# Double-buffered second layer norm (xhat2, h2) with reordered Pool and TensorE schedules and a shared buffer for the attention weights and one-hots

A Trainium2 kernel in raw Bass, reviewed for correctness before it was run.

## The reference

~~~python
import numpy as np
import jax
import jax.numpy as jnp
def _softmax(x, axis=-1):
    return jax.nn.softmax(x, axis=axis)
def _gelu(x):
    return jax.nn.gelu(x, approximate=True)
def _silu(x):
    return jax.nn.silu(x)
def _sigmoid(x):
    return jax.nn.sigmoid(x)
def _layernorm(x, axis=-1, eps=1e-05):
    m = jnp.mean(x, axis=axis, keepdims=True)
    v = jnp.var(x, axis=axis, keepdims=True)
    return (x - m) / jnp.sqrt(v + eps)
def _scatter_add(tgt, idx, src, axis=0):
    return tgt.at[idx].add(src)
def _segment_sum(src, seg, n):
    return jax.ops.segment_sum(src, seg, n)
kernel_name = 'mk_adaln_d1_jaxref_r8_64adff'
def setup_inputs(seed: int=0):
    np.random.seed(seed)
    _w = jnp.asarray
    def _L0_attn_setup():
        import jax, jax.numpy as jnp
        import numpy as np
        BATCH, SEQ, D_MODEL, D_STATE = (4, 512, 256, 128)
        key = jax.random.key(seed)
        kx, kb, kc = jax.random.split(key, 3)
        x = jax.random.normal(kx, (BATCH, SEQ, D_MODEL), dtype=jnp.float32)
        B = jax.random.normal(kb, (D_STATE, D_MODEL), dtype=jnp.float32) * 0.01
        C = jax.random.normal(kc, (D_MODEL, D_STATE), dtype=jnp.float32) * 0.01
        D = jnp.zeros((D_MODEL,), dtype=jnp.float32)
        return {'x': x, 'B': B, 'C': C, 'D': D}
    _L0_attn_in = _L0_attn_setup()
    def _L0_ffn_setup():
        import jax, jax.numpy as jnp
        import numpy as np
        B, S, H, I, E = (2, 64, 256, 512, 8)
        JITTER_EPS = 0.01
        NEG_INF = float('-inf')
        def _route(logits):
            max1 = jnp.max(logits, axis=-1, keepdims=True)
            ind1 = jnp.argmax(logits, axis=-1, keepdims=True)
            factor1 = jnp.maximum(jnp.abs(logits), max1)
            mask1 = (max1 - logits) / factor1 > 2.0 * JITTER_EPS
            gates1 = jax.nn.softmax(jnp.where(mask1, NEG_INF, logits), axis=-1)
            mult1 = jnp.take_along_axis(gates1, ind1, axis=-1)
            sel1_onehot = jax.nn.one_hot(ind1[..., 0], E, dtype=jnp.bool_)
            masked_scores = jnp.where(sel1_onehot, NEG_INF, logits)
            max2 = jnp.max(masked_scores, axis=-1, keepdims=True)
            ind2 = jnp.argmax(masked_scores, axis=-1, keepdims=True)
            factor2 = jnp.maximum(jnp.abs(logits), max2)
            mask2 = (max2 - masked_scores) / factor2 > 2.0 * JITTER_EPS
            gates2 = jax.nn.softmax(jnp.where(mask2, NEG_INF, masked_scores), axis=-1)
            mult2 = jnp.take_along_axis(gates2, ind2, axis=-1)
            return (jnp.concatenate([mult1, mult2], axis=-1), jnp.concatenate([ind1, ind2], axis=-1))
        key = jax.random.key(seed)
        ks = jax.random.split(key, 5)
        std = 0.02
        return {'hidden_states': jax.random.normal(ks[0], (B, S, H), jnp.float32), 'gate_w': jax.random.normal(ks[1], (E, H), jnp.float32) * std, 'w1': jax.random.normal(ks[2], (E, I, H), jnp.float32) * std, 'w2': jax.random.normal(ks[3], (E, H, I), jnp.float32) * std, 'w3': jax.random.normal(ks[4], (E, I, H), jnp.float32) * std}
    _L0_ffn_in = _L0_ffn_setup()
    _L0_c = _w((lambda *s: np.random.randn(*s).astype(np.float32) * 0.05)(4, 256))
    _L0_wmod = _w((lambda *s: np.random.randn(*s).astype(np.float32) * 0.05)(256, 6 * 256) * 256 ** (-0.5))
    _d = {'L0_attn_x': _L0_attn_in['x'], 'L0_attn_B': _L0_attn_in['B'], 'L0_attn_C': _L0_attn_in['C'], 'L0_attn_D': _L0_attn_in['D'], 'L0_ffn_gate_w': _L0_ffn_in['gate_w'], 'L0_ffn_w1': _L0_ffn_in['w1'], 'L0_ffn_w2': _L0_ffn_in['w2'], 'L0_ffn_w3': _L0_ffn_in['w3'], 'L0_c': _L0_c, 'L0_wmod': _L0_wmod}
    _x0 = _d['L0_attn_x']
    _d['L0_attn_x'] = jax.random.normal(jax.random.fold_in(jax.random.key(seed), 1), (4, 512, 256), dtype=_x0.dtype)
    del _x0
    return _d
def reference(L0_attn_x, L0_attn_B, L0_attn_C, L0_attn_D, L0_ffn_gate_w, L0_ffn_w1, L0_ffn_w2, L0_ffn_w3, L0_c, L0_wmod):
    def _L0_attn_ref(x, B, C, D):
        import jax, jax.numpy as jnp
        import numpy as np
        BATCH, SEQ, D_MODEL, D_STATE = (4, 512, 256, 128)
        state = jnp.tanh(jnp.einsum('bsd,nd->bsn', x, B))
        return jnp.einsum('bsn,dn->bsd', state, C) + D * x
    def _L0_ffn_ref(hidden_states, gate_w, w1, w2, w3):
        import jax, jax.numpy as jnp
        import numpy as np
        B, S, H, I, E = (2, 64, 256, 512, 8)
        JITTER_EPS = 0.01
        NEG_INF = float('-inf')
        def _route(logits):
            max1 = jnp.max(logits, axis=-1, keepdims=True)
            ind1 = jnp.argmax(logits, axis=-1, keepdims=True)
            factor1 = jnp.maximum(jnp.abs(logits), max1)
            mask1 = (max1 - logits) / factor1 > 2.0 * JITTER_EPS
            gates1 = jax.nn.softmax(jnp.where(mask1, NEG_INF, logits), axis=-1)
            mult1 = jnp.take_along_axis(gates1, ind1, axis=-1)
            sel1_onehot = jax.nn.one_hot(ind1[..., 0], E, dtype=jnp.bool_)
            masked_scores = jnp.where(sel1_onehot, NEG_INF, logits)
            max2 = jnp.max(masked_scores, axis=-1, keepdims=True)
            ind2 = jnp.argmax(masked_scores, axis=-1, keepdims=True)
            factor2 = jnp.maximum(jnp.abs(logits), max2)
            mask2 = (max2 - masked_scores) / factor2 > 2.0 * JITTER_EPS
            gates2 = jax.nn.softmax(jnp.where(mask2, NEG_INF, masked_scores), axis=-1)
            mult2 = jnp.take_along_axis(gates2, ind2, axis=-1)
            return (jnp.concatenate([mult1, mult2], axis=-1), jnp.concatenate([ind1, ind2], axis=-1))
        b, s, h = hidden_states.shape
        x = hidden_states.reshape(-1, h)
        logits = x @ gate_w.T
        mult, sel = _route(logits)
        combine = jnp.einsum('tk,tke->te', mult, jax.nn.one_hot(sel, E, dtype=x.dtype))
        h1 = jnp.einsum('th,eih->eti', x, w1)
        h3 = jnp.einsum('th,eih->eti', x, w3)
        act = jax.nn.silu(h1) * h3
        y = jnp.einsum('eti,ehi->eth', act, w2)
        out = jnp.einsum('eth,te->th', y, combine)
        return out.reshape(b, s, h)
    x = L0_attn_x
    mod = (_silu(L0_c) @ L0_wmod).reshape(L0_c.shape[0], 6, 1, -1)
    sa, ca, ga, sb, cb, gb = (mod[:, 0], mod[:, 1], mod[:, 2], mod[:, 3], mod[:, 4], mod[:, 5])
    ga = (2 * (ga >= 0) - 1) * jnp.maximum(jnp.abs(ga), 0.25)
    gb = (2 * (gb >= 0) - 1) * jnp.maximum(jnp.abs(gb), 0.25)
    h = _layernorm(x, axis=-1) * (1 + ca) + sa
    x = x + ga * _L0_attn_ref(h, L0_attn_B, L0_attn_C, L0_attn_D)
    h = _layernorm(x, axis=-1) * (1 + cb) + sb
    x = x + gb * _L0_ffn_ref(h, L0_ffn_gate_w, L0_ffn_w1, L0_ffn_w2, L0_ffn_w3)
    return x
_drawn_inputs = setup_inputs
def setup_inputs(seed=0):
    import zlib
    import numpy as np
    out = dict(_drawn_inputs(seed))
    spreads = {'L0_attn_D': (0.0, 0.33)}
    factors = {'L0_attn_B': 8.0,
     'L0_attn_C': 8.0,
     'L0_ffn_gate_w': 7.78,
     'L0_ffn_w1': 6.834,
     'L0_ffn_w2': 6.755,
     'L0_ffn_w3': 6.755}
    for name, (base, spread) in spreads.items():
        noise = np.random.default_rng([zlib.crc32(name.encode()), seed]).standard_normal(out[name].shape)
        drawn = base * np.exp(spread * noise) if base else spread * noise
        out[name] = jnp.asarray(drawn.astype(out[name].dtype))
    for name, factor in factors.items():
        out[name] = (out[name] * factor).astype(out[name].dtype)
    return out
~~~

## The kernel before

This version passed the check below.

Parts that the change does not touch are left out, as marked.

~~~python
from contextlib import ExitStack
import concourse.bass as bass
from concourse import mybir
P = 128
BATCH, SEQ, D, NSTATE = 4, 512, 256, 128
E, I, TOPK = 8, 512, 2
TOKENS = BATCH * SEQ
TILES = TOKENS // P
PB = SEQ // P
KD = D // P
KI = I // P
SLOT_TILES = TOKENS * TOPK // P + E - 1
ALWAYS = TOKENS * TOPK // P + E // 2
W3 = KD * I
W2 = 2 * W3
WSTEP = W2 + KI * D
MROW = 3 * D
PIECES = 3
GROUPS = 4
ROWS = 4
EPS = 1e-5
JITTER2 = 0.02
FAR = -3.0e38
F32 = mybir.dt.float32
BF16 = mybir.dt.bfloat16
F16 = mybir.dt.float16
I32 = mybir.dt.int32
U32 = mybir.dt.uint32
ALU = mybir.AluOpType
ACT = mybir.ActivationFunctionType
AX_X = mybir.AxisListType.X
C_ID = 0
C_UP = C_ID + P
C_IOTA = C_UP + P
C_TOK = C_IOTA + P
C_TIE = C_TOK + 2 * TILES
C_TRASH = C_TIE + E
C_BEFORE = C_TRASH + 1
C_END = C_BEFORE + E * E
def build(nc, x_in, bT_in, c_in, dT_in, gw_in, w_in, cond_in, wmod_in, const_in, out):
    ctx = ExitStack()
    with ctx:
        def sb(name, cols, dt=F32):
            return ctx.enter_context(nc.sbuf_tensor(name, [P, cols], dt))
        def sem(name):
            return ctx.enter_context(nc.semaphore(name))
        h2_dram = nc.dram_tensor("h2_gb_rows", (TOKENS, 2 * D), F32, kind="Internal").ap()
        mod_dram = nc.dram_tensor("mod_rows", (BATCH, 3 * D), F32, kind="Internal").ap()
        w = sb("experts", E * WSTEP)
        x = sb("x", TILES * D)
        wmod = sb("wmod", 2 * KD * MROW)
        const = sb("const", C_END)
        bT = sb("bT", KD * NSTATE)
        c_nat = sb("c_nat", KD * NSTATE)
        dT = sb("dT", KD)
        gw = sb("gw", KD * E)
        cond = sb("cond", KD * BATCH)
        cond_silu = sb("cond_silu", KD * BATCH)
        WC = KD * BATCH
        mod_col = sb("mod_col", 5 * WC)
        gate_tmp = sb("gate_tmp", 2 * WC)
        ga_d = sb("ga_d", WC)
        mod_row = sb("mod_row", 2 * MROW)
        row_tmp = sb("row_tmp", 2 * D)
        mod_all = sb("mod_all", BATCH * 3 * D)
        c_ga = sb("c_ga", BATCH * D)
        diag = sb("diag", BATCH * D)
        stats = sb("stats", PB * 6)
        mean_var = sb("mean_var", PB * 2)
        var_eps = sb("var_eps", PB)
        rstd = sb("rstd", PB)
        stats2 = sb("stats2", PB * 6)
        mean_var2 = sb("mean_var2", PB * 2)
        var_eps2 = sb("var_eps2", PB)
        minus_mean2 = sb("minus_mean2", PB)
        rstd2 = sb("rstd2", PB)
        shift2 = sb("shift2", PB)
        minus_half = sb("minus_half", PB)
        work = sb("work", 4 * PB * D)
        xhat = work[:, 0:PB * D]
        xhat2 = work[:, PB * D:2 * PB * D]
        hT = work[:, 2 * PB * D:3 * PB * D]
        h2T = work[:, 3 * PB * D:4 * PB * D]
        c_scaled = xhat2
        stateT = sb("stateT", SEQ)
        h2 = sb("h2", PB * D)
        R = PB * E
        TE = TILES * E
        NP = TOPK * TILES
        logit = sb("logit", 2 * TE)
        logit_abs = sb("logit_abs", TE)
        top = sb("top", NP)
        tie = sb("tie", TE)
        tie_max = sb("tie_max", TILES)
        pick = sb("pick", 2 * TE)
        below = sb("below", 2 * TE)
        scale = sb("scale", TE)
        keep = sb("keep", 2 * TE)
        expo = sb("expo", 2 * TE)
        expo_sum = sb("expo_sum", NP)
        gate = sb("gate", NP)
        both = sb("both", TE, BF16)
        upper_b = sb("upper_b", P, BF16)
        ones_b = sb("ones_b", P, BF16)
        slot_of = sb("slot_of", TE)
        slot_pick = sb("slot_pick", 2 * TE)
        slot = sb("slot", NP)
        slot_i = sb("slot_i", NP, I32)
        lo_i = sb("lo_i", NP, I32)
        hi_i = sb("hi_i", NP, I32)
        lo_h = sb("lo_h", NP, F16)
        lo_hot = sb("lo_hot", NP * P, F16)
        cnt_i = sb("cnt_i", E, I32)
        tiles_i = sb("tiles_i", E, I32)
        tiles_of = sb("tiles_of", E)
        tiles_before = sb("tiles_before", E * E)
        first_slot = sb("first_slot", E)
        end_tile = sb("end_tile", E)
        hi_h = sb("hi_h", NP, F16)
        gate_hi = sb("gate_hi", NP, F16)
        gate_lo = sb("gate_lo", NP, F16)
        gate_rest = sb("gate_rest", NP)
        iota_h = sb("iota_h", P, F16)
        past = sb("past", SLOT_TILES * E)
        expert_f = sb("expert_f", SLOT_TILES)
        expert_off = sb("expert_off", SLOT_TILES, I32)
        load_need = sb("load_need", SLOT_TILES, I32)
        tiles_used = sb("tiles_used", 1, I32)
        warm_in = sb("warm_in", 512, BF16)
        HV = 3 * SLOT_TILES
        hi_hot = sb("hi_hot", NP * SLOT_TILES, F16)
        hi_val = wmod[:, :].bitcast(F16)[:, 0:NP * HV]
        slot_tab = sb("slot_tab", HV)
        slot_gate = sb("slot_gate", SLOT_TILES)
# ... lines 135 to 138 left out
        to_now = sb("to_now", 1, U32)
        rows = [work[:, 2 * n * D:2 * (n + 1) * D] for n in range(ROWS)]
        rest = work[:, 2 * ROWS * D:]
        rowsT = rest[:, 0:KD * P]
        y_gated = rest[:, KD * P:KD * P + D]
        silu = rest[:, 2 * D:2 * D + I]
        act_ = rest[:, 2 * D + I:2 * D + 2 * I]
        actT = rest[:, 2 * D + 2 * I:2 * D + 2 * I + KI * P]
        ident = const[:, C_ID:C_ID + P]
        bank = [ctx.enter_context(nc.psum_tensor(f"bank{n}", [P, 512], F32)) for n in range(8)]
        xhatT_ps = bank[0:2]
# ... lines 150 to 208 left out
        h2T_ps_ready = sem("h2T_psum_ready")
        h2T_ready = sem("h2T_ready")
        logits_ready = sem("logits_psum_ready")
        logits_out = sem("logits_copied")
        h2_stored = sem("h2_rows_stored")
        gb_stored = sem("gb_rows_stored")
        x1_stored = sem("x1_stored_to_output")
        both_ready = sem("both_choices_ready")
        dve_done = sem("vector_step_done")
# ... lines 218 to 242 left out
        UNROLL = 4
        LAST = ALWAYS - 1
        HEAD = 2 + (LAST - 2) % UNROLL
        assert UNROLL == ROWS and (LAST - HEAD) % UNROLL == 0
        MORE = range(ALWAYS, SLOT_TILES)
        def slots_used(engine):
            return engine.value_load(tiles_used[0:1, 0:1], min_val=0, max_val=SLOT_TILES)
        @block.sync
        def _(sp):
            def x_rows(ap, b, n):
                return ap[b * SEQ:(b + n) * SEQ, :].rearrange("(j p) d -> p j d", p=P)
            def tiles(t, b, n):
                return t[:, b * PB * D:(b + n) * PB * D].rearrange("p (j d) -> p j d", d=D)
            def load_piece(n):
                part = WSTEP // PIECES
                sp.dma_start(w[:, bass.ds(n * part, part)], w_in[:, bass.ds(n * part, part)]).then_inc(w_loaded, 16)
            half = KD * MROW
            sp.dma_start(cond[:, :], cond_in).then_inc(cond_loaded, 16)
            sp.dma_start(tiles(x, 0, 1), x_rows(x_in, 0, 1)).then_inc(x_first_loaded, 16)
            sp.dma_start(wmod[:, 0:half], wmod_in[:, 0:half]).then_inc(wmod_a_loaded, 16)
            sp.dma_start(const[:, :], const_in).then_inc(const_loaded, 16)
            sp.dma_start(c_nat[:, :], c_in).then_inc(small_loaded, 16)
            sp.dma_start(bT[:, :], bT_in).then_inc(small_loaded, 16)
            sp.dma_start(dT[:, :], dT_in).then_inc(small_loaded, 16)
            sp.dma_start(gw[:, :], gw_in).then_inc(small_loaded, 16)
            sp.dma_start(wmod[:, half:2 * half], wmod_in[:, half:2 * half]).then_inc(wmod_b_loaded, 16)
            sp.dma_start(tiles(x, 1, 1), x_rows(x_in, 1, 1)).then_inc(x_second_loaded, 16)
            sp.dma_start(tiles(x, 2, 2), x_rows(x_in, 2, 2)).then_inc(x_rest_loaded, 16)
            sp.wait_ge(modrow_done, 1)
            sp.dma_start(mod_dram, mod_row[0:BATCH, MROW:2 * MROW]).then_inc(mod_stored, 16)
            sp.wait_ge(mod_stored, 16)
            sp.dma_start(mod_all[:, :], mod_dram.rearrange("(a b) c -> a (b c)", a=1).to_broadcast((P, BATCH * MROW)))\
                .then_inc(mod_spread, 16)
            sp.wait_ge(mod_spread, 16)
            with sp.Fori(0, BATCH) as b:
                sp.dma_start(h2_dram[bass.ds(b * SEQ, SEQ), D:2 * D].rearrange("(j p) d -> p j d", p=P),
                             mod_all[:, bass.ds(b * MROW + 2 * D, D)].unsqueeze(1).to_broadcast((P, PB, D)))\
                    .then_inc(gb_stored, 16)
            load_piece(0)
            with sp.Fori(0, BATCH) as b:
                sp.wait_ge(x1_ready, 2 * b + 2)
                sp.dma_start(out[bass.ds(b * SEQ, SEQ), :].rearrange("(j p) d -> p j d", p=P),
                             x[:, bass.ds(b * (PB * D), PB * D)].rearrange("p (j d) -> p j d", d=D))\
                    .then_inc(x1_stored, 16)
                sp.wait_ge(h2_ready, b + 1)
                sp.dma_start(h2_dram[bass.ds(b * SEQ, SEQ), 0:D].rearrange("(j p) d -> p j d", p=P),
                             h2[:, :].rearrange("p (j d) -> p j d", d=D)).then_inc(h2_stored, 16)
            with sp.Fori(1, PIECES * E) as n:
                sp.wait_ge(w_loaded, 16 * n)
                load_piece(n)
        NG = NP // GROUPS
        CHOICE_PARTS = ((0, TILES - PB), (TILES - PB, TILES))
        def by_tile(ap, g):
            return ap[:, g * NG:(g + 1) * NG].unsqueeze(2).to_broadcast((P, NG, SLOT_TILES))
        def tile_hots(g):
            return hi_hot[:, g * NG * SLOT_TILES:(g + 1) * NG * SLOT_TILES].rearrange("p (n s) -> p n s", s=SLOT_TILES)
        def tile_values(g, m):
            vals = hi_val[:, g * NG * HV:(g + 1) * NG * HV].rearrange("p (n v) -> p n v", v=HV)
            return vals[:, :, m * SLOT_TILES:(m + 1) * SLOT_TILES]
        @block.gpsimd
        def _(pool):
            pool.memset(warm_in[:, :], 1.0).then_inc(warm_set, 1)
            pool.memset(minus_half[:, :], -0.5).then_inc(consts_set, 1)
            pool.memset(ones_b[:, :], 1.0).then_inc(consts_set, 1)
            pool.wait_ge(consts_set, 2)
            def power1(b):
                pool.wait_ge(var_ready, b + 1)
                pool.tensor_tensor(rstd[:, :], var_eps[:, :], minus_half[:, :], ALU.pow).then_inc(rstd_ready, 1)
            def power2(b):
                pool.wait_ge(var2_ready, b + 1)
                pool.tensor_tensor(rstd2[:, :], var_eps2[:, :], minus_half[:, :], ALU.pow).then_inc(rstd2_ready, 1)
                pool.wait_ge(rstd2_ready, b + 1)
                pool.tensor_tensor(shift2[:, :], minus_mean2[:, :], rstd2[:, :], ALU.mult).then_inc(shift2_ready, 1)
            def row(b, m):
                return mod_all[:, b * MROW + m * D:b * MROW + (m + 1) * D].unsqueeze(1).to_broadcast((P, PB, D))
            h2_tiles = h2[:, :].rearrange("p (j d) -> p j d", d=D)
            def scale_h2(b):
                pool.wait_ge(xhat2_ready, PB * (b + 1))
                if b:
                    pool.wait_ge(h2_stored, 16 * b)
                pool.tensor_tensor(h2_tiles, xhat2.rearrange("p (j d) -> p j d", d=D), row(b, 1), ALU.mult)\
                    .then_inc(h2_scaled, 1)
            def shift_h2(b):
                pool.wait_ge(h2_scaled, b + 1)
                pool.tensor_tensor(h2_tiles, h2_tiles, row(b, 0), ALU.add).then_inc(h2_ready, 1)
            power1(0)
            power1(1)
            power1(2)
            power2(0)
            pool.wait_ge(mod_spread, 16)
            for b in range(1, BATCH):
                if b + 2 < BATCH:
                    power1(b + 2)
                scale_h2(b - 1)
                power2(b)
                shift_h2(b - 1)
            scale_h2(BATCH - 1)
            shift_h2(BATCH - 1)
            for g in range(GROUPS):
                pool.wait_ge(hots_ready, g + 1)
                for m, val in enumerate((gate_hi, gate_lo)):
                    pool.tensor_tensor(tile_values(g, m + 1), tile_hots(g), by_tile(val, g), ALU.mult)\
                        .then_inc(gate_vals_ready, 1)
            copies = pool.alloc_register("index_copies")
            def copy_index(now, table, s, count):
                pool.tensor_copy(now, table[:, bass.ds(s, 1)]).then_inc(idx_ready, 1)
                if count is None:
                    pool.reg_add(copies, copies, 1)
                    count = copies
                pool.wait_ge(gb_stored, 16 * BATCH)
                pool.wait_ge(idx_ready, count)
            def fetch(s, h, count=None):
                copy_index(from_now[:, h:h + 1], row_from, s, count)
                pool.indirect_dma_start(rows[h], None, h2_dram,
                                        bass.IndirectOffsetOnAxis(ap=from_now[:, h:h + 1], axis=0))\
                    .then_inc(rows_loaded[h], 16)
            def add_back(s, count=None):
                pool.wait_ge(y_gated_ready, s + 1)
                copy_index(to_now[:, :], row_to, s, count)
                pool.indirect_dma_start(out, bass.IndirectOffsetOnAxis(ap=to_now[:, :], axis=0), y_gated,
                                        None, compute_op=ALU.add).then_inc(y_added, 16)
            pool.wait_ge(from_ready, 1)
            pool.wait_ge(h2_stored, 16 * BATCH)
            pool.wait_ge(x1_stored, 16 * BATCH)
            fetch(0, 0, 1)
            fetch(1, 1, 2)
# ... lines 369 to 377 left out
            pool.reg_mov(copies, done)
            with pool.Fori(0, (LAST - HEAD) // UNROLL - 1) as r:
                s0 = r * UNROLL + HEAD
                for u in range(UNROLL):
# ... lines 382 to 386 left out
            def finish(s_now, last, copies_made):
                for s in range(s_now, last + 2):
                    if s + 2 <= last and last == LAST:
                        fetch(s + 2, (s + 2) % ROWS, copies_made + 1)
                        copies_made += 1
# ... lines 392 to 394 left out
                pool.wait_ge(y_added, 16 * (last + 1))
                return copies_made
            used = slots_used(pool)
            done = finish(s0, LAST, done)
            with pool.If(used > ALWAYS):
                for s in MORE:
                    fetch(s, s % ROWS, done + 1)
                    done += 1
                finish(ALWAYS + 1, SLOT_TILES - 1, done)
        @block.scalar
        def _(act):
            act.wait_ge(cond_loaded, 16)
            act.activation(cond_silu[:, :], cond[:, :], ACT.Silu).then_inc(cond_done, 1)
            def modulate(b):
                for k in range(KD):
                    act.wait_ge(xhatT_ready, KD * b + k + 1)
                    act.activation(hT[:, k * SEQ:(k + 1) * SEQ], xhatT_ps[k][:, :], ACT.Identity,
                                   bias=mod_col[:, k * BATCH + b:k * BATCH + b + 1],
                                   scale=mod_col[:, WC + k * BATCH + b:WC + k * BATCH + b + 1]).then_inc(hT_ready, 1)
            def state(b):
                act.wait_ge(state_ps_ready, b + 1)
                act.activation(stateT[:, :], state_ps[:, :], ACT.Tanh).then_inc(state_ready, 1)
            def normalize2(b):
                act.wait_ge(shift2_ready, b + 1)
                for q in range(PB):
                    act.activation(xhat2[:, q * D:(q + 1) * D], x[:, (b * PB + q) * D:(b * PB + q + 1) * D], ACT.Identity,
                                   bias=shift2[:, q:q + 1], scale=rstd2[:, q:q + 1]).then_inc(xhat2_ready, 1)
            def modulate2(b):
                for k in range(KD):
                    act.wait_ge(h2T_ps_ready, b + 1)
                    act.activation(h2T[:, k * SEQ:(k + 1) * SEQ], h2T_ps[k][:, :], ACT.Identity,
                                   bias=mod_col[:, 3 * WC + k * BATCH + b:3 * WC + k * BATCH + b + 1],
                                   scale=mod_col[:, 4 * WC + k * BATCH + b:4 * WC + k * BATCH + b + 1]).then_inc(h2T_ready, 1)
            act.wait_ge(row_a_ready, 1)
            act.activation(mod_row[0:BATCH, 2 * D:3 * D], row_a_ps[1][0:BATCH, 0:D], ACT.Copy).then_inc(row_a_done, 1)
            act.wait_ge(modcol_done, 1)
            modulate(0)
            def diagonals(b):
                for k in range(KD):
                    last = act.activation(diag[:, b * D + k * P:b * D + (k + 1) * P], ident, ACT.Copy,
                                          scale=ga_d[:, k * BATCH + b:k * BATCH + b + 1])
                last.then_inc(diag_ready, 1)
            def copy_c_ga(n):
                act.wait_ge(c_ga_ps_ready, n + 1)
                act.activation(c_ga[:, n * 512:(n + 1) * 512], c_ga_ps[n][:, :], ACT.Copy).then_inc(c_ga_ready, 1)
            act.wait_ge(const_loaded, 16)
            act.wait_ge(ga_d_ready, 1)
            diagonals(0)
            copy_c_ga(0)
            state(0)
            copy_c_ga(1)
            for b in range(1, BATCH):
                diagonals(b)
            for b in range(BATCH):
                if b + 1 < BATCH:
                    act.wait_ge(attn_ready, 2 * (b + 1))
                    modulate(b + 1)
                    state(b + 1)
                if b == 1:
                    act.wait_ge(modcol_done, 2)
                if b >= 2:
                    act.wait_ge(logits_ready, b - 1)
                if b >= 1:
                    modulate2(b - 1)
                    act.wait_ge(h2_scaled, b)
                normalize2(b)
            act.wait_ge(logits_ready, BATCH - 1)
            modulate2(BATCH - 1)
            for n, (j0, j1) in enumerate(CHOICE_PARTS):
                for c in range(TOPK):
                    cols = slice(c * TE + j0 * E, c * TE + j1 * E)
                    act.wait_ge(below_ready, TOPK * n + c + 1)
                    act.activation(expo[:, cols], below[:, cols], ACT.Exp, scale=-1.0).then_inc(expo_ready, 1)
            for g in range(GROUPS):
                act.wait_ge(hots_ready, g + 1)
                for n in range(NG):
                    act.activation(tile_values(g, 0)[:, n, :], tile_hots(g)[:, n, :], ACT.Copy,
                                   scale=const[:, C_TOK + g * NG + n:C_TOK + g * NG + n + 1]).then_inc(tok_vals_ready, 1)
            act.activation(cond_silu[:, :], cond[:, :], ACT.Silu)
            def copy_rowsT(s):
# ... lines 475 to 486 left out
            for s in range(HEAD):
                tile(s)
            with act.Fori(0, (LAST - HEAD) // UNROLL) as r:
                s0 = r * UNROLL + HEAD
                for u in range(UNROLL):
                    tile(s0 + u)
            tile(LAST, False)
            with act.If(used > ALWAYS):
                copy_rowsT(ALWAYS)
                for s in MORE:
                    tile(s, s + 1 < SLOT_TILES)
        @block.tensor
        def _(pe):
            def transpose_xhat(b):
                pe.wait_ge(xhat_ready, b + 1)
                for k in range(KD):
                    for q in range(PB):
                        last = pe.transpose(xhatT_ps[k][:, q * P:(q + 1) * P],
                                            xhat[:, q * D + k * P:q * D + (k + 1) * P], ident)
                    last.then_inc(xhatT_ready, 1)
            def mod_rows(ps, half):
                for n, (col, width) in enumerate(((0, 512), (512, 256))):
                    for k in range(KD):
                        c0 = (half * KD + k) * MROW + col
                        last = pe.matmul(ps[n][0:BATCH, 0:width], cond_silu[:, k * BATCH:(k + 1) * BATCH],
                                         wmod[:, c0:c0 + width], start=(k == 0), stop=(k == KD - 1))
                return last
            def mod_columns(ps, ms):
                for n, m in enumerate(ms):
                    for c in range(KD):
                        last = pe.matmul(ps[:, n * WC + c * BATCH:n * WC + (c + 1) * BATCH],
                                         mod_row[0:BATCH, m * D + c * P:m * D + (c + 1) * P], ident[0:BATCH, 0:BATCH],
                                         start=True, stop=True)
                return last
            def keep_warm(n):
                for _ in range(n):
                    pe.matmul(warm_ps[:, :], warm_in[:, 0:P], warm_in[:, :], start=True, stop=True)
            def state_in(b):
                for k in range(KD):
                    pe.wait_ge(hT_ready, KD * b + k + 1)
                    last = pe.matmul(state_ps[:, :], bT[:, k * NSTATE:(k + 1) * NSTATE], hT[:, k * SEQ:(k + 1) * SEQ],
                                     start=(k == 0), stop=(k == KD - 1))
                last.then_inc(state_ps_ready, 1)
            def attn(b):
# ... lines 531 to 533 left out
                for q in range(PB):
                    o = attn_ps[q // 2]
                    c0 = (q % 2) * D
                    pe.matmul(o[:, c0:c0 + D], stateT[:, q * P:(q + 1) * P], c_ga[:, b * D:(b + 1) * D],
                              start=True, stop=False)
                    for k in range(KD):
                        last = pe.matmul(o[:, c0 + k * P:c0 + (k + 1) * P], hT[:, k * SEQ + q * P:k * SEQ + (q + 1) * P],
                                         diag[:, b * D + k * P:b * D + (k + 1) * P], start=False, stop=(k == KD - 1))
                    if q % 2:
                        last.then_inc(attn_ready, 1)
            def transpose_xhat2(b):
                for q in range(PB):
                    pe.wait_ge(xhat2_ready, PB * b + q + 1)
                    for k in range(KD):
                        last = pe.transpose(h2T_ps[k][:, q * P:(q + 1) * P],
                                            xhat2[:, q * D + k * P:q * D + (k + 1) * P], ident)
                last.then_inc(h2T_ps_ready, 1)
            def logits(b):
                pe.wait_ge(h2T_ready, KD * (b + 1))
                for q in range(PB):
                    for k in range(KD):
                        last = pe.matmul(logit_ps[:, q * E:(q + 1) * E],
                                         h2T[:, k * SEQ + q * P:k * SEQ + (q + 1) * P], gw[:, k * E:(k + 1) * E],
                                         start=(k == 0), stop=(k == KD - 1))
                last.then_inc(logits_ready, 1)
            pe.wait_ge(warm_set, 1)
            keep_warm(14)
            pe.wait_ge(cond_done, 1)
            pe.wait_ge(wmod_a_loaded, 16)
            mod_rows(row_a_ps, 0).then_inc(row_a_ready, 1)
            pe.wait_ge(const_loaded, 16)
            transpose_xhat(0)
            pe.wait_ge(row_a_done, 2)
            mod_columns(col_a_ps, (0, 1, 2)).then_inc(col_a_ready, 1)
            pe.wait_ge(wmod_b_loaded, 16)
            mod_rows(row_b_ps, 1).then_inc(row_b_ready, 1)
            def transpose_c(n):
                pe.wait_ge(hT_ready, n + 1)
                pe.wait_ge(c_scaled_ready, n + 1)
                for i in range(4):
                    last = pe.transpose(c_ga_ps[n][:, i * P:(i + 1) * P], c_scaled[:, (4 * n + i) * P:(4 * n + i + 1) * P],
                                        ident)
                last.then_inc(c_ga_ps_ready, 1)
            transpose_c(0)
            pe.wait_ge(small_loaded, 64)
            state_in(0)
            transpose_c(1)
            for b in range(BATCH):
                if b >= 1:
                    if b + 1 < BATCH:
                        transpose_xhat(b + 1)
                    pe.wait_ge(x1_ready, 2 * b)
                attn(b)
                if b == 0:
                    pe.wait_ge(c_ga_ready, 2)
                    transpose_xhat(1)
                    pe.wait_ge(row_b_done, 2)
                    pe.wait_ge(modcol_done, 1)
                    mod_columns(col_b_ps, (3, 4)).then_inc(col_b_ready, 1)
                if b >= 3:
                    pe.wait_ge(logits_out, b - 2)
                if b == 2:
                    pe.wait_ge(modcol_done, 2)
                if b >= 2:
                    logits(b - 2)
                if b >= 1:
                    transpose_xhat2(b - 1)
                if b + 1 < BATCH:
                    state_in(b + 1)
            pe.wait_ge(logits_out, BATCH - 2)
            keep_warm(6)
            logits(BATCH - 2)
            keep_warm(6)
            transpose_xhat2(BATCH - 1)
            keep_warm(6)
            pe.wait_ge(logits_out, BATCH - 1)
            logits(BATCH - 1)
            keep_warm(10)
            pe.wait_ge(both_ready, 2)
            for j in range(TILES):
                last = pe.matmul(count_ps, ones_b[:, :], both[:, j * E:(j + 1) * E],
                                 start=(j == 0), stop=(j == TILES - 1))
            last.then_inc(count_ready, 1)
            pe.matmul(rank_ps, upper_b[:, :], both[:, :], start=True, stop=False)
            for d in range(1, TILES):
                last = pe.matmul(rank_ps[:, d * E:TE], ones_b[:, :], both[:, 0:TE - d * E],
                                 start=False, stop=(d == TILES - 1))
            last.then_inc(rank_ready, 1)
            keep_warm(28)
            for g in range(GROUPS):
                pe.wait_ge(lo_hot_ready, g + 1)
                pe.wait_ge(tok_vals_ready, NG * (g + 1))
                pe.wait_ge(gate_vals_ready, 2 * (g + 1))
                for n in range(g * NG, (g + 1) * NG):
                    last = pe.matmul(tab_ps[:, 0:HV], lo_hot[:, n * P:(n + 1) * P], hi_val[:, n * HV:(n + 1) * HV],
                                     start=(n == 0), stop=(n == NP - 1))
                if g == GROUPS - 2:
                    keep_warm(3)
            last.then_inc(table_ps_ready, 1)
            keep_warm(22)
            def transpose_rows(s, h, count):
                pe.wait_ge(rows_loaded[h], count)
                for k in range(KD):
                    last = pe.transpose(rowsT_ps[:, k * P:(k + 1) * P], rows[h][:, k * P:(k + 1) * P], ident)
                last.then_inc(rowsT_ps_ready, 1)
            def weights_needed(s):
                return pe.value_load(load_need[0:1, bass.ds(s, 1)], min_val=16 * PIECES, max_val=16 * PIECES * E)
            def up(s, off, need):
                pe.wait_ge(rowsT_ready, s + 1)
                pe.wait_ge(w_loaded, need)
                for m, ps, done in ((0, up1_ps, up1_ready), (W3, up3_ps, up3_ready)):
                    for k in range(KD):
                        last = pe.matmul(ps[:, :], rowsT[:, k * P:(k + 1) * P], w[:, bass.ds(off + m + k * I, I)],
                                         start=(k == 0), stop=(k == KD - 1))
                    last.then_inc(done, 1)
            def down(s, off):
                pe.wait_ge(actT_ready, s + 1)
                for k in range(KI):
                    last = pe.matmul(y_ps[:, 0:D], actT[:, k * P:(k + 1) * P], w[:, bass.ds(off + W2 + k * D, D)],
                                     start=(k == 0), stop=(k == KI - 1))
                last.then_inc(y_ready, 1)
            def transpose_act(s):
                pe.wait_ge(act_ready, s + 1)
                for k in range(KI):
                    last = pe.transpose(actT_ps[:, k * P:(k + 1) * P], act_[:, k * P:(k + 1) * P], ident)
                last.then_inc(actT_ps_ready, 1)
            def weight_column(s):
                return pe.value_load(expert_off[0:1, bass.ds(s, 1)], min_val=0, max_val=(E - 1) * WSTEP)
            pe.wait_ge(table_ready, 1)
            transpose_rows(0, 0, 16)
            up(0, weight_column(0), weights_needed(0))
            def step(s, h, count, off, with_down=True):
# ... lines 666 to 671 left out
                up(s + 1, off[2], need)
                return off[1:]
            off = [None, weight_column(0)]
            off = step(0, 1, 16, off, False)
            for s in range(1, HEAD):
                if s >= 2:
                    pe.wait_ge(y_gated_ready, s - 1)
                off = step(s, (s + 1) % ROWS, 16 * ((s + 1) // ROWS + 1), off)
            with pe.Fori(0, (LAST - HEAD) // UNROLL) as r:
                s0 = r * UNROLL + HEAD
                off = [weight_column(s0 - 1), weight_column(s0)]
# ... lines 683 to 703 left out
        def _(dve):
# ... lines 705 to 715 left out
            def statistics(b):
# ... lines 717 to 719 left out
                moments(stats, mean_var)
                dve.tensor_scalar(var_eps[:, :], mean_var[:, 1:2 * PB:2], EPS, None, ALU.add).then_inc(var_ready, 1)
            def normalize(b):
                dve.wait_ge(rstd_ready, b + 1)
# ... lines 724 to 730 left out
            def residual(b):
                for g in range(2):
                    dve.wait_ge(attn_ready, 2 * b + g + 1)
                    xs = x[:, (b * PB + 2 * g) * D:(b * PB + 2 * g + 2) * D]
                    dve.tensor_tensor(xs, attn_ps[g][:, :], xs, ALU.add).then_inc(x1_ready, 1)
                    dve.wait_ge(x1_ready, 2 * b + g + 1)
                    for q in (2 * g, 2 * g + 1):
                        last = dve.bn_stats(stats2[:, q * 6:(q + 1) * 6], x_tile(b, q))
# ... lines 739 to 742 left out
                dve.tensor_scalar(minus_mean2[:, :], mean_var2[:, 0:2 * PB:2], -1.0, None, ALU.mult)
                dve.tensor_scalar(var_eps2[:, :], mean_var2[:, 1:2 * PB:2], EPS, None, ALU.add).then_inc(var2_ready, 1)
            def copy_logits(b):
                dve.wait_ge(logits_ready, b + 1)
                dve.tensor_copy(logit[:, b * R:(b + 1) * R], logit_ps).then_inc(logits_out, 1)
            def clamp_gate(out_, in_, t_sign, t_abs):
                dve.tensor_scalar(t_sign, in_, 0.0, 2.0, ALU.is_ge, ALU.mult)
# ... lines 750 to 762 left out
            dve.wait_ge(col_a_ready, 1)
            dve.tensor_copy(mod_col[:, 0:3 * WC], col_a_ps[:, 0:3 * WC]).then_inc(modcol_done, 1)
            dve.wait_ge(modcol_done, 1)
            ga = mod_col[:, 2 * WC:3 * WC]
            link(clamp_gate(ga, ga, gate_tmp[:, 0:WC], gate_tmp[:, WC:2 * WC]))
            dve.wait_ge(small_loaded, 64)
            dve.tensor_tensor(ga_d[:, :].rearrange("p (k b) -> p k b", b=BATCH),
                              ga.rearrange("p (k b) -> p k b", b=BATCH),
                              dT[:, :].unsqueeze(2).to_broadcast((P, KD, BATCH)), ALU.mult).then_inc(ga_d_ready, 1)
            for b in range(BATCH):
                for k in range(KD):
# ... lines 774 to 793 left out
            dve.wait_ge(col_b_ready, 1)
            dve.tensor_copy(mod_col[:, 3 * WC:5 * WC], col_b_ps[:, 0:2 * WC]).then_inc(modcol_done, 1)
            for b in range(1, BATCH):
                if b + 1 < BATCH:
# ... lines 798 to 836 left out
            copy_logits(BATCH - 2)
            dve.wait_ge(logits_out, BATCH - 1)
            choose(*CHOICE_PARTS[0])
            thresholds(*CHOICE_PARTS[0], 0)
            copy_logits(BATCH - 1)
            dve.wait_ge(logits_out, BATCH)
            choose(*CHOICE_PARTS[1])
            thresholds(*CHOICE_PARTS[1], TOPK)
# ... lines 845 to 888 left out
            dve.wait_ge(table_ps_ready, 1)
            dve.tensor_scalar(row_from[:, :], tab_ps[:, 0:SLOT_TILES], -1.0, 0.0, ALU.add, ALU.max).then_inc(from_ready, 1)
            link(dve.tensor_copy(slot_tab[:, :], tab_ps[:, 0:HV]))
            token1 = slot_tab[:, 0:SLOT_TILES]
# ... lines 893 to 897 left out
            def gate_up(s):
                dve.wait_ge(silu_ready, s + 1)
                dve.wait_ge(up3_ready, s + 1)
                dve.tensor_tensor(act_, silu, up3_ps[:, :], ALU.mult).then_inc(act_ready, 1)
            def gate_y(s, h, wait_added=True):
                dve.wait_ge(y_ready, s + 1)
                if wait_added:
                    dve.wait_ge(y_added, 16 * s)
                dve.scalar_tensor_tensor(y_gated, y_ps[:, 0:D], slot_gate[:, bass.ds(s, 1)], rows[h][:, D:2 * D],
                                         ALU.mult, ALU.mult).then_inc(y_gated_ready, 1)
            used = slots_used(dve)
            gate_up(0)
# ... lines 910 to 928 left out
def kernel(**inputs):
# ... lines 930 to 944 left out
    const[:, C_TOK:C_TOK + 2 * TILES] = 1 + np.arange(P)[:, None] + P * np.tile(np.arange(TILES), 2)
# ... lines 946 to 960 left out
    aps = [nc.dram_tensor(n, a.shape, F32, kind="ExternalInput").ap() for n, a in feeds.items()]
    out = nc.dram_tensor("out", (TOKENS + P, D), F32, kind="ExternalOutput").ap()
# ... lines 963 to 966 left out
~~~

## The change

The change lets neighbouring batches overlap in the second layer norm. `xhat2` and `h2` each get two halves chosen by batch parity, so normalising, scaling, transposing and storing one batch need not wait for the one before. TensorE moves `transpose_xhat2` and `state_in` ahead of the router logits, and Pool computes `power2(3)` before the last two scale and shift pairs. The SBUF for the extra halves comes from laying `lo_hot` over `c_ga` and `diag`, which are dead by then.

~~~diff
--- before.py
+++ after.py
@@ -62,10 +62,11 @@
         ga_d = sb("ga_d", WC)
         mod_row = sb("mod_row", 2 * MROW)
         row_tmp = sb("row_tmp", 2 * D)
         mod_all = sb("mod_all", BATCH * 3 * D)
-        c_ga = sb("c_ga", BATCH * D)
-        diag = sb("diag", BATCH * D)
+        attn_w = sb("attn_w", 2 * BATCH * D)
+        c_ga = attn_w[:, 0:BATCH * D]
+        diag = attn_w[:, BATCH * D:]
         stats = sb("stats", PB * 6)
         mean_var = sb("mean_var", PB * 2)
         var_eps = sb("var_eps", PB)
         rstd = sb("rstd", PB)
@@ -77,14 +78,14 @@
         shift2 = sb("shift2", PB)
         minus_half = sb("minus_half", PB)
         work = sb("work", 4 * PB * D)
         xhat = work[:, 0:PB * D]
-        xhat2 = work[:, PB * D:2 * PB * D]
+        xhat2 = [work[:, PB * D:2 * PB * D], sb("xhat2_odd", PB * D)]
         hT = work[:, 2 * PB * D:3 * PB * D]
         h2T = work[:, 3 * PB * D:4 * PB * D]
-        c_scaled = xhat2
+        c_scaled = xhat2[0]
         stateT = sb("stateT", SEQ)
-        h2 = sb("h2", PB * D)
+        h2 = sb("h2", 2 * PB * D)
         R = PB * E
         TE = TILES * E
         NP = TOPK * TILES
         logit = sb("logit", 2 * TE)
@@ -108,9 +109,9 @@
         slot_i = sb("slot_i", NP, I32)
         lo_i = sb("lo_i", NP, I32)
         hi_i = sb("hi_i", NP, I32)
         lo_h = sb("lo_h", NP, F16)
-        lo_hot = sb("lo_hot", NP * P, F16)
+        lo_hot = attn_w[:, :].bitcast(F16)[:, 0:NP * P]
         cnt_i = sb("cnt_i", E, I32)
         tiles_i = sb("tiles_i", E, I32)
         tiles_of = sb("tiles_of", E)
         tiles_before = sb("tiles_before", E * E)
@@ -278,16 +279,19 @@
                 sp.dma_start(h2_dram[bass.ds(b * SEQ, SEQ), D:2 * D].rearrange("(j p) d -> p j d", p=P),
                              mod_all[:, bass.ds(b * MROW + 2 * D, D)].unsqueeze(1).to_broadcast((P, PB, D)))\
                     .then_inc(gb_stored, 16)
             load_piece(0)
-            with sp.Fori(0, BATCH) as b:
-                sp.wait_ge(x1_ready, 2 * b + 2)
-                sp.dma_start(out[bass.ds(b * SEQ, SEQ), :].rearrange("(j p) d -> p j d", p=P),
-                             x[:, bass.ds(b * (PB * D), PB * D)].rearrange("p (j d) -> p j d", d=D))\
-                    .then_inc(x1_stored, 16)
-                sp.wait_ge(h2_ready, b + 1)
-                sp.dma_start(h2_dram[bass.ds(b * SEQ, SEQ), 0:D].rearrange("(j p) d -> p j d", p=P),
-                             h2[:, :].rearrange("p (j d) -> p j d", d=D)).then_inc(h2_stored, 16)
+            with sp.Fori(0, BATCH // 2) as pair:
+                for odd in range(2):
+                    b = pair * 2 + odd
+                    sp.wait_ge(x1_ready, 2 * b + 2)
+                    sp.dma_start(out[bass.ds(b * SEQ, SEQ), :].rearrange("(j p) d -> p j d", p=P),
+                                 x[:, bass.ds(b * (PB * D), PB * D)].rearrange("p (j d) -> p j d", d=D))\
+                        .then_inc(x1_stored, 16)
+                    sp.wait_ge(h2_ready, b + 1)
+                    sp.dma_start(h2_dram[bass.ds(b * SEQ, SEQ), 0:D].rearrange("(j p) d -> p j d", p=P),
+                                 h2[:, odd * PB * D:(odd + 1) * PB * D].rearrange("p (j d) -> p j d", d=D))\
+                        .then_inc(h2_stored, 16)
             with sp.Fori(1, PIECES * E) as n:
                 sp.wait_ge(w_loaded, 16 * n)
                 load_piece(n)
         NG = NP // GROUPS
@@ -309,36 +313,42 @@
                 pool.wait_ge(var_ready, b + 1)
                 pool.tensor_tensor(rstd[:, :], var_eps[:, :], minus_half[:, :], ALU.pow).then_inc(rstd_ready, 1)
             def power2(b):
                 pool.wait_ge(var2_ready, b + 1)
+                if b:
+                    pool.wait_ge(xhat2_ready, PB * b)
                 pool.tensor_tensor(rstd2[:, :], var_eps2[:, :], minus_half[:, :], ALU.pow).then_inc(rstd2_ready, 1)
                 pool.wait_ge(rstd2_ready, b + 1)
                 pool.tensor_tensor(shift2[:, :], minus_mean2[:, :], rstd2[:, :], ALU.mult).then_inc(shift2_ready, 1)
             def row(b, m):
                 return mod_all[:, b * MROW + m * D:b * MROW + (m + 1) * D].unsqueeze(1).to_broadcast((P, PB, D))
-            h2_tiles = h2[:, :].rearrange("p (j d) -> p j d", d=D)
+            def h2_tiles(b):
+                return h2[:, (b % 2) * PB * D:(b % 2 + 1) * PB * D].rearrange("p (j d) -> p j d", d=D)
             def scale_h2(b):
                 pool.wait_ge(xhat2_ready, PB * (b + 1))
-                if b:
-                    pool.wait_ge(h2_stored, 16 * b)
-                pool.tensor_tensor(h2_tiles, xhat2.rearrange("p (j d) -> p j d", d=D), row(b, 1), ALU.mult)\
+                if b >= 2:
+                    pool.wait_ge(h2_stored, 16 * (b - 1))
+                pool.tensor_tensor(h2_tiles(b), xhat2[b % 2].rearrange("p (j d) -> p j d", d=D), row(b, 1), ALU.mult)\
                     .then_inc(h2_scaled, 1)
             def shift_h2(b):
                 pool.wait_ge(h2_scaled, b + 1)
-                pool.tensor_tensor(h2_tiles, h2_tiles, row(b, 0), ALU.add).then_inc(h2_ready, 1)
+                pool.tensor_tensor(h2_tiles(b), h2_tiles(b), row(b, 0), ALU.add).then_inc(h2_ready, 1)
             power1(0)
             power1(1)
             power1(2)
             power2(0)
+            power1(3)
             pool.wait_ge(mod_spread, 16)
-            for b in range(1, BATCH):
-                if b + 2 < BATCH:
-                    power1(b + 2)
-                scale_h2(b - 1)
-                power2(b)
-                shift_h2(b - 1)
-            scale_h2(BATCH - 1)
-            shift_h2(BATCH - 1)
+            scale_h2(0)
+            power2(1)
+            shift_h2(0)
+            scale_h2(1)
+            power2(2)
+            shift_h2(1)
+            power2(3)
+            for b in (2, 3):
+                scale_h2(b)
+                shift_h2(b)
             for g in range(GROUPS):
                 pool.wait_ge(hots_ready, g + 1)
                 for m, val in enumerate((gate_hi, gate_lo)):
                     pool.tensor_tensor(tile_values(g, m + 1), tile_hots(g), by_tile(val, g), ALU.mult)\
@@ -415,10 +425,13 @@
                 act.wait_ge(state_ps_ready, b + 1)
                 act.activation(stateT[:, :], state_ps[:, :], ACT.Tanh).then_inc(state_ready, 1)
             def normalize2(b):
                 act.wait_ge(shift2_ready, b + 1)
+                if b >= 2:
+                    act.wait_ge(h2_scaled, b - 1)
+                    act.wait_ge(h2T_ps_ready, b - 1)
                 for q in range(PB):
-                    act.activation(xhat2[:, q * D:(q + 1) * D], x[:, (b * PB + q) * D:(b * PB + q + 1) * D], ACT.Identity,
+                    act.activation(xhat2[b % 2][:, q * D:(q + 1) * D], x[:, (b * PB + q) * D:(b * PB + q + 1) * D], ACT.Identity,
                                    bias=shift2[:, q:q + 1], scale=rstd2[:, q:q + 1]).then_inc(xhat2_ready, 1)
             def modulate2(b):
                 for k in range(KD):
                     act.wait_ge(h2T_ps_ready, b + 1)
@@ -455,9 +468,8 @@
                 if b >= 2:
                     act.wait_ge(logits_ready, b - 1)
                 if b >= 1:
                     modulate2(b - 1)
-                    act.wait_ge(h2_scaled, b)
                 normalize2(b)
             act.wait_ge(logits_ready, BATCH - 1)
             modulate2(BATCH - 1)
             for n, (j0, j1) in enumerate(CHOICE_PARTS):
@@ -545,9 +557,9 @@
                 for q in range(PB):
                     pe.wait_ge(xhat2_ready, PB * b + q + 1)
                     for k in range(KD):
                         last = pe.transpose(h2T_ps[k][:, q * P:(q + 1) * P],
-                                            xhat2[:, q * D + k * P:q * D + (k + 1) * P], ident)
+                                            xhat2[b % 2][:, q * D + k * P:q * D + (k + 1) * P], ident)
                 last.then_inc(h2T_ps_ready, 1)
             def logits(b):
                 pe.wait_ge(h2T_ready, KD * (b + 1))
                 for q in range(PB):
@@ -578,35 +590,38 @@
             pe.wait_ge(small_loaded, 64)
             state_in(0)
             transpose_c(1)
             for b in range(BATCH):
+                if b >= 2 and b + 1 < BATCH:
+                    transpose_xhat(b + 1)
                 if b >= 1:
-                    if b + 1 < BATCH:
-                        transpose_xhat(b + 1)
                     pe.wait_ge(x1_ready, 2 * b)
                 attn(b)
                 if b == 0:
                     pe.wait_ge(c_ga_ready, 2)
                     transpose_xhat(1)
                     pe.wait_ge(row_b_done, 2)
                     pe.wait_ge(modcol_done, 1)
                     mod_columns(col_b_ps, (3, 4)).then_inc(col_b_ready, 1)
-                if b >= 3:
-                    pe.wait_ge(logits_out, b - 2)
-                if b == 2:
-                    pe.wait_ge(modcol_done, 2)
+                if b == 1:
+                    transpose_xhat(2)
                 if b >= 2:
-                    logits(b - 2)
+                    pe.wait_ge(h2T_ready, KD * (b - 1))
                 if b >= 1:
                     transpose_xhat2(b - 1)
                 if b + 1 < BATCH:
                     state_in(b + 1)
+                if b == 2:
+                    pe.wait_ge(modcol_done, 2)
+                if b >= 3:
+                    pe.wait_ge(logits_out, b - 2)
+                if b >= 2:
+                    logits(b - 2)
             pe.wait_ge(logits_out, BATCH - 2)
-            keep_warm(6)
             logits(BATCH - 2)
             keep_warm(6)
             transpose_xhat2(BATCH - 1)
-            keep_warm(6)
+            keep_warm(4)
             pe.wait_ge(logits_out, BATCH - 1)
             logits(BATCH - 1)
             keep_warm(10)
             pe.wait_ge(both_ready, 2)
~~~

## The check

The check is the build for the chip, then a run in the instruction-level simulator with its race detector on. The run must end, and the outputs must be finite and agree with the reference within bounds. The ways it can end:

A. it passes
B. a data race: two accesses to the same memory (SBUF, PSUM or DRAM) that nothing orders, a PSUM bank conflict among them
C. a semaphore race: a wait that different increments can meet, or an increment or clear that is not ordered with a wait and can change what the wait sees
D. deadlock or hang: instructions wait on each other for ever, whether the build finds the cycle, the simulator stops, or the run times out
E. NaN or inf turns up in an output or on the way
F. wrong values: finite, but they differ from the reference by more than the check allows
G. a read of memory that was never written or still holds another tile's data, or an access out of bounds
H. the build refuses the kernel: no space, an operand or instruction that the hardware rules do not allow, or a check of the builder such as low-precision accumulation
I. the chip stops the program with an error

## The review, before the run

**h2 and `h2_stored` (least trusted).** Pool writes each half in `scale_h2` and `shift_h2`, and an SP DMA reads it. The old code waited for `16 * b` before every `scale_h2(b)` with b > 0. Store b-1 had therefore landed before store b could be issued, and only one store was ever in flight.

Now `if b >= 2: pool.wait_ge(h2_stored, 16 * (b - 1))` leaves `scale_h2(1)` without any wait on the stores.
- Pool runs `scale_h2(0)`, `shift_h2(0)`, `scale_h2(1)`, `shift_h2(1)`, and the last raises `h2_ready` to 2.
- SP waits only on `x1_ready` and `h2_ready` before issuing store 1. Nothing on that path includes the completion of store 0.
- `scale_h2(2)` waits for 16 while stores 0 and 1 may both be outstanding, each adding up to 16 to the same semaphore. Eight from each meets the wait while store 0 still reads half 0, which Pool then overwrites.
- `scale_h2(3)` waits for 32. Stores 0, 1 and 2 can supply that total before store 1 is complete.

The Trainium skill's page "DMA: Bandwidth & Descriptors" says completions are not FIFO per issuing engine. It asks for one semaphore per in-flight slot. Sharing the SP queue therefore does not close this.

The rest of the kernel avoids the pattern. `w_loaded` is serialised by `sp.wait_ge(w_loaded, 16 * n)`, `rows_loaded[h]` is per buffer, and `small_loaded`, `gb_stored` and `x1_stored` are awaited in the visible code only at full totals. In simulated time store 0 may well finish early, so values would be right. A detector working from ordering should still object to the wait.

**xhat2.** `normalize2(b)` for b >= 2 waits `h2_scaled >= b-1` and `h2T_ps_ready >= b-1`. These cover both readers of the same half, `scale_h2(b-2)` and `transpose_xhat2(b-2)`. Half 0 also holds `c_scaled`, whose reads finish before ACT's `copy_c_ga(1)`. Safe.

**rstd2 and shift2.** `power2(b)` now waits `xhat2_ready >= PB * b`, so all four activations of batch b-1 have read them. This replaces the order that `scale_h2` used to give. Safe.

**h2T PSUM and SBUF.** `pe.wait_ge(h2T_ready, KD * (b - 1))` protects the PSUM pair before `transpose_xhat2(b-1)`. For batch 3 the wait inside `logits(2)` does it. `modulate2` still waits on `logits_ready` before rewriting `h2T`. Safe.

**logit_ps.** `logits(0)` still follows `modcol_done >= 2`, and `logits(1)` follows `logits_out >= 1`. The old order already ran `transpose_xhat2` and `state_in` without waiting for the copy of the logits, so sharing a bank there is unlikely.

**Deadlock.** PE trip 2 needs `h2T_ready` 2, then `xhat2_ready` 8, then `hT_ready` 8. ACT supplies `modulate2(0)`, `normalize2(1)` and `modulate(3)` without needing `logits(0)`. PE trip 3 needs `modulate2(1)`, which follows `logits_ready` 1 from trip 2. Pool's `power2(3)` needs `residual(3)` and `xhat2_ready` 12, and neither depends on `scale_h2(2)`. `normalize2(3)` needs `h2_scaled` 2, already supplied by `scale_h2(1)`. Moving `transpose_xhat(2)` after `attn(1)` needs only that `residual(0)` precedes `normalize(3)` on DVE. The visible loop head suggests that it does. No cycle found.

**lo_hot over attn_w.** 32*128 fp16 is 8192 bytes per partition, equal to 2048 fp32. Its producer is in lines left out, but it needs slots derived from `rank_ready`. That comes after the last attention matmul on PE, and DVE has also waited for `attn_ready` 8. Safe.

**Space.** `lo_hot` returns 8 KiB. `xhat2_odd` and the larger `h2` take 4 KiB each. Net zero.

**SP loop.** `b = pair * 2 + odd` covers 0 to 3, and the store's half matches Pool's `b % 2`. The store count is still four, so `16 * BATCH` is met.

**Numerics.** No arithmetic changes.

Chances: A 26%, B 9%, C 58%, D 3%, E 0.5%, F 1.5%, G 0.5%, H 1%, I 0.5%.
Forecast: C.

## The result

The version failed with a semaphore race.

~~~text
SemaphoreRace: Pool (I-215) waits for semaphore $146 h2_rows_stored >= 16, which can be met by SP (I-125) (incremented it to 16) and also by SP (I-151) (incremented it to 32): on hardware the wait may pass after either.
~~~

## The repair

A later version passed the same check. Against the failing version:

~~~diff
--- before.py
+++ after.py
@@ -205,19 +205,19 @@
         attn_ready = sem("attn_psum_ready")
         x1_ready = sem("x1_ready")
         xhat2_ready = sem("xhat2_ready")
         h2_scaled = sem("h2_scaled")
         h2_ready = sem("h2_ready")
         h2T_ps_ready = sem("h2T_psum_ready")
         h2T_ready = sem("h2T_ready")
         logits_ready = sem("logits_psum_ready")
         logits_out = sem("logits_copied")
-        h2_stored = sem("h2_rows_stored")
+        h2_stored = [sem("h2_rows_stored_even"), sem("h2_rows_stored_odd")]
         gb_stored = sem("gb_rows_stored")
         x1_stored = sem("x1_stored_to_output")
         both_ready = sem("both_choices_ready")
         dve_done = sem("vector_step_done")
         below_ready = sem("distances_ready")
         expo_ready = sem("exponentials_ready")
         rank_ready = sem("ranks_psum_ready")
         count_ready = sem("expert_totals_ready")
         lo_hot_ready = sem("slot_in_tile_one_hots_ready")
@@ -284,19 +284,19 @@
                 for odd in range(2):
                     b = pair * 2 + odd
                     sp.wait_ge(x1_ready, 2 * b + 2)
                     sp.dma_start(out[bass.ds(b * SEQ, SEQ), :].rearrange("(j p) d -> p j d", p=P),
                                  x[:, bass.ds(b * (PB * D), PB * D)].rearrange("p (j d) -> p j d", d=D))\
                         .then_inc(x1_stored, 16)
                     sp.wait_ge(h2_ready, b + 1)
                     sp.dma_start(h2_dram[bass.ds(b * SEQ, SEQ), 0:D].rearrange("(j p) d -> p j d", p=P),
                                  h2[:, odd * PB * D:(odd + 1) * PB * D].rearrange("p (j d) -> p j d", d=D))\
-                        .then_inc(h2_stored, 16)
+                        .then_inc(h2_stored[odd], 16)
             with sp.Fori(1, PIECES * E) as n:
                 sp.wait_ge(w_loaded, 16 * n)
                 load_piece(n)
         NG = NP // GROUPS
         CHOICE_PARTS = ((0, TILES - PB), (TILES - PB, TILES))
         def by_tile(ap, g):
             return ap[:, g * NG:(g + 1) * NG].unsqueeze(2).to_broadcast((P, NG, SLOT_TILES))
         def tile_hots(g):
             return hi_hot[:, g * NG * SLOT_TILES:(g + 1) * NG * SLOT_TILES].rearrange("p (n s) -> p n s", s=SLOT_TILES)
@@ -320,19 +320,19 @@
                 pool.wait_ge(rstd2_ready, b + 1)
                 pool.tensor_tensor(shift2[:, :], minus_mean2[:, :], rstd2[:, :], ALU.mult).then_inc(shift2_ready, 1)
             def row(b, m):
                 return mod_all[:, b * MROW + m * D:b * MROW + (m + 1) * D].unsqueeze(1).to_broadcast((P, PB, D))
             def h2_tiles(b):
                 return h2[:, (b % 2) * PB * D:(b % 2 + 1) * PB * D].rearrange("p (j d) -> p j d", d=D)
             def scale_h2(b):
                 pool.wait_ge(xhat2_ready, PB * (b + 1))
                 if b >= 2:
-                    pool.wait_ge(h2_stored, 16 * (b - 1))
+                    pool.wait_ge(h2_stored[b % 2], 16 * (b // 2))
                 pool.tensor_tensor(h2_tiles(b), xhat2[b % 2].rearrange("p (j d) -> p j d", d=D), row(b, 1), ALU.mult)\
                     .then_inc(h2_scaled, 1)
             def shift_h2(b):
                 pool.wait_ge(h2_scaled, b + 1)
                 pool.tensor_tensor(h2_tiles(b), h2_tiles(b), row(b, 0), ALU.add).then_inc(h2_ready, 1)
             power1(0)
             power1(1)
             power1(2)
             power2(0)
@@ -366,19 +366,20 @@
                 pool.indirect_dma_start(rows[h], None, h2_dram,
                                         bass.IndirectOffsetOnAxis(ap=from_now[:, h:h + 1], axis=0))\
                     .then_inc(rows_loaded[h], 16)
             def add_back(s, count=None):
                 pool.wait_ge(y_gated_ready, s + 1)
                 copy_index(to_now[:, :], row_to, s, count)
                 pool.indirect_dma_start(out, bass.IndirectOffsetOnAxis(ap=to_now[:, :], axis=0), y_gated,
                                         None, compute_op=ALU.add).then_inc(y_added, 16)
             pool.wait_ge(from_ready, 1)
-            pool.wait_ge(h2_stored, 16 * BATCH)
+            for odd in range(2):
+                pool.wait_ge(h2_stored[odd], 16 * BATCH // 2)
             pool.wait_ge(x1_stored, 16 * BATCH)
             fetch(0, 0, 1)
             fetch(1, 1, 2)
             fetch(2, 2, 3)
             pool.wait_ge(table_ready, 1)
             done = 3
             for s in range(1, HEAD):
                 fetch(s + 2, (s + 2) % ROWS, done + 1)
                 if s >= 2:
~~~

## Why

**The fault.** Pool refills the halves of `h2` under a wait on a semaphore that two unordered stores raise. The lines are these, with SP's `.then_inc(h2_stored, 16)` on every store:

`if b >= 2:`
`pool.wait_ge(h2_stored, 16 * (b - 1))`

**Which wait the tool names.** The version has three waits on `h2_stored`. `scale_h2(2)` waits for 16, `scale_h2(3)` for 32, and the wait before the first `fetch` for 16 * 4 = 64. The message says `>= 16`, so I-215 is the wait in `scale_h2(2)`. The two SP increments come from the two copies of the store inside `for odd in range(2)`. The one that took the count to 16 is the store of batch 0, and the one that took it to 32 is the store of batch 1.

**How two stores come to be in flight.**
1. Pool runs `scale_h2(0)` and `shift_h2(0)`, so `h2_ready` is 1 and SP may issue store 0 from half 0.
2. `scale_h2(1)` no longer waits on the stores. `shift_h2(1)` raises `h2_ready` to 2.
3. SP's waits before store 1 are on `x1_ready` and on `h2_ready >= 2`. Neither depends on store 0 being complete, so store 1 can be outstanding beside it.
4. `scale_h2(2)` wants store 0 finished with half 0. A count of 16 does not say which store supplied it.

The earlier version waited for `16 * b` before each `scale_h2(b)` with b > 0. Store b needs `h2_ready >= b + 1`, which came after that wait, so store b-1 had finished before store b could be issued. Loosening that wait for the two halves of `h2` removed that order and left one counter.

By the same arithmetic, `scale_h2(3)` waits for 32 while stores 0, 1 and 2 can all have been issued. The message names only the wait for 16. Whether the detector would also have reported the wait for 32 is not shown.

**The repair.** It gives each half its own semaphore.
- `.then_inc(h2_stored[odd], 16)` counts each half's stores apart.
- `pool.wait_ge(h2_stored[b % 2], 16 * (b // 2))` asks for 16 on the even semaphore at b = 2 and 16 on the odd one at b = 3.
- Store 2, the next to raise the even semaphore, needs `h2_ready >= 3`. That comes only from `shift_h2(2)`, after the wait. Store 3 stands in the same relation to the odd wait. Each semaphore therefore has at most one store in flight while Pool waits on it, and only the intended store can meet the wait.
- The loop before the first `fetch` waits for `16 * BATCH // 2` = 32 on each semaphore, which is the total of its two stores. The split makes this change necessary.

This is a cure. Pool now waits for completion of the store that reads the half about to be overwritten, and the stores of the two halves may still overlap. No line of the repair is unrelated.

**The rest of the change.** The repair touches only `h2_stored`, and the later version passed the same check. The remaining edits are therefore accepted by that check: `xhat2` in two halves, the new orders on Pool and TensorE, and `lo_hot` over `attn_w`.

**Not settled.** The run does not show whether the failing version would have given wrong values. Restoring `16 * b` on the single semaphore should also restore the order, at the cost of the overlap of stores (not run).

## On a chip

It could do harm: the Trainium skill's page "DMA: Bandwidth & Descriptors" says up to 16 engines post their shares independently, and that two DMAs in flight on one semaphore can fill a wait before the first has landed. Pool could then overwrite half 0 with batch 2 while store 0 still reads it, leaving wrong rows in `h2_dram`. Nothing shown says how often; `scale_h2(2)` first waits for `xhat2_ready` 12, which may often give store 0 time to finish.

## The review in hindsight

The review was right in cause, place and letter. It put `h2_stored` first as the least trusted place. The deciding step was to follow SP's waits before store 1 and conclude "Nothing on that path includes the completion of store 0." It set that against the old `16 * b` wait, which had kept one store in flight, and it named the wait for 16 in `scale_h2(2)`, the one the tool reports. It also declined to let the shared SP queue close the doubt.

One statement was wider than its support. "The rest of the kernel avoids the pattern" leaves out `y_added`, which is also waited on at partial totals through `dve.wait_ge(y_added, 16 * s)`. In the visible lines, when `wait_added` is left true, that wait precedes the `y_gated_ready` increment on which `add_back(s)` waits. The adds are then serialised, so the omission did no harm here.

The 26% left on a pass was generous once the path had been traced, since no visible line closed it.

## What to carry to other kernels

When a buffer that a DMA drains is split in two, look again at the semaphore that guards its reuse: a count that was exact with one transfer in flight can become ambiguous with two. For each wait on a DMA semaphore, list every DMA that may have been issued before the wait passes, and require that only the intended ones can make up the count. The Trainium skill's page "DMA: Bandwidth & Descriptors" gives the rule, one semaphore per in-flight slot, and issuing from one queue is no substitute. When a semaphore is split, its final-total waits must be split with it.
